# A change to a kernel

A Trainium2 kernel in raw Bass for eight cores. Each change is traced through the code before it is run; then its result is given, and at the end why.

## The inputs

The reference program's inputs, by name, type and shape, before any split over the cores:

~~~text
L0_attn_x: float32 [4, 2048, 2048]
L0_attn_W_qkv: float32 [2048, 6144]
L0_attn_W_o: float32 [2048, 2048]
L0_ffn_W: float32 [2048, 2048]
L0_ffn_bias: float32 [2048]
L0_ffn_rw1: float32 [64, 2048]
L0_ffn_rb1: float32 [64]
L0_ffn_rw2: float32 [32, 64]
L0_ffn_rb2: float32 [32]
L0_ffn_A: float32 [16, 16, 2048]
L0_ffn_B: float32 [16, 2048, 16]
L0_ffn_gates: float32 [16]
~~~

## The kernel

This version passes the check below. Parts that the changes do not touch are left out, as marked.

~~~python
import numpy as np
from contextlib import ExitStack
import concourse.bass as bass
import concourse.mybir as mybir
from concourse.bass_utils import run_bass_kernel_spmd
F32 = mybir.dt.float32
AF = mybir.ActivationFunctionType
ALU = mybir.AluOpType
AX = mybir.AxisListType
D = 2048
H = 16
DH = 128
S = 2048
NB = 4
OWN = 1024
NSLOT = 8
BLOCKS = [list(range(0, 32, 2)), list(range(1, 32, 2))]
SQRT_DH = float(np.sqrt(np.float64(DH)))
INV_SQRT_DH = 1.0 / SQRT_DH
SLOPES = [2.0 ** (-8.0 / (h + 1)) for h in range(H)]
EPS = 1e-5
NEG_BIG = -1e30
D3 = 3 * D
QX, KX, VX = "q", "k", "v"
PASSES = [
# ... lines 26 to 44 left out
NPASS = len(PASSES)
NPAIR = 4 * NPASS
RES = []
for _p in range(NPASS):
    RES.append(RES[-1] + (PASSES[_p][2] != PASSES[_p - 1][2]) if _p else 0)
NRES = RES[-1] + 1
RES_PASS = [RES.index(_r) for _r in range(NRES)]
ROLE = [dict(A11=0, A12=1, A21=2, A22=3, S1=4, S2=5, S4=6, spare0=7, spare1=8)]
# ... lines 53 to 56 left out
def puts_out(p):
    return PASSES[p][5] not in ("M1", "M2")
SUM_PAIR = ([1 + 2 * n // 3 for n in range(32)] + [24 + 3 * n // 2 for n in range(16)])
def set_tiles(what, e, n):
    return sum(1 for m in range(16 * what, min(n + 1, 16 * what + 16)) if m % 3 == e)
OUT_BEFORE = [4 * sum(puts_out(_q) for _q in range(_p)) for _p in range(NPASS + 1)]
def step_chunks(t):
    lo = 64 * t
    mid = 512 + 32 * t
    return [(lo, mid), (mid, 1024)] if lo < 512 else [(lo, 1024)]
def value_chunks(t):
    lo = 64 * t
    return [(lo, 512), (512, 1024)] if lo < 512 else [(lo, 1024)]
FPAIRS = ([(0, "wo", j) for j in range(8)] + [(1, "wo", j) for j in range(8)] +
          [(2, "a", 0)] + [(2, "w", j) for j in range(8)] +
          [(3, "a", 0)] + [(3, "w", j) for j in range(8)])
NF = len(FPAIRS)
FIRST_OF = [0, 8, 16, 25]
LAST_OF = [7, 15, 24, 33]
def bp_loads(u):
    return sum(1 for v in range(u + 1) if FPAIRS[v][1] == "w" and v % 2 == u % 2)
# ... lines 78 to 80 left out
CHH = CH0[-1]
def build_program():
    nc = bass.Bass("TRN2", target_bir_lowering=False)
    xT = nc.dram_tensor("xT", [D, S], F32, kind="ExternalInput")
    xblk = nc.dram_tensor("xblk", [16, 4, 128, 512], F32, kind="ExternalInput")
    wkblk = nc.dram_tensor("wkblk", [16, 4, 128, 512], F32, kind="ExternalInput")
    wqblk = nc.dram_tensor("wqblk", [16, 4, 128, 512], F32, kind="ExternalInput")
    wv = nc.dram_tensor("wv", [D, D], F32, kind="ExternalInput")
    woblk = nc.dram_tensor("woblk", [16, 2, 128, 1024], F32, kind="ExternalInput")
    wblk = nc.dram_tensor("wblk", [16, 2, 128, 1024], F32, kind="ExternalInput")
    ablk = nc.dram_tensor("ablk", [2, 2, 128, 1024], F32, kind="ExternalInput")
    biascd = nc.dram_tensor("biascd", [128, 16], F32, kind="ExternalInput")
    rw1T = nc.dram_tensor("rw1T", [D, 64], F32, kind="ExternalInput")
    rb1d = nc.dram_tensor("rb1d", [64], F32, kind="ExternalInput")
    rw2T16 = nc.dram_tensor("rw2T16", [64, 16], F32, kind="ExternalInput")
    rb2d = nc.dram_tensor("rb2d", [16], F32, kind="ExternalInput")
    gatesd = nc.dram_tensor("gatesd", [16], F32, kind="ExternalInput")
    bPblk = nc.dram_tensor("bPblk", [8, 128, 512], F32, kind="ExternalInput")
    ehotd = nc.dram_tensor("ehotd", [16, 256], F32, kind="ExternalInput")
    posd = nc.dram_tensor("posd", [128, 1024], F32, kind="ExternalInput")
    identd = nc.dram_tensor("identd", [128, 128], F32, kind="ExternalInput")
    outd = nc.dram_tensor("out", [D, OWN], F32, kind="ExternalOutput")
    q_hbm = nc.dram_tensor("q_hbm", [D, OWN], F32)
    k_hbm = nc.dram_tensor("k_hbm", [D, S], F32)
    v_hbm = nc.dram_tensor("v_hbm", [S, D], F32)
    xsum = nc.dram_tensor("xsum", [4, 1024, 1024], F32)
    wvsum = nc.dram_tensor("wvsum", [4, 1024, 1024], F32)
    wksum = nc.dram_tensor("wksum", [4, 8, 2, 128, 512], F32)
    def dap(t, offset, dims):
        return bass.AP(t, offset, dims)
    with ExitStack() as g:
        base = (nc.sbuf_base + 63) // 64 * 64
        def at(name, offset, cols, rows=128):
            return nc.alloc_sbuf_tensor_at(name, [rows, cols], F32, offset=base + offset)
        def sem(name):
            return g.enter_context(nc.semaphore(name))
        banks = [g.enter_context(nc.psum_tensor(f"bank{i}", [128, 512], F32))
                 for i in range(8)]
        R = ([at(f"R{i}", 8192 * i, 2048) for i in range(8)] + [at("R8", 176128, 2048)])
        M = dict(M1=at("M1", 65536, 8192), M2=at("M2", 98304, 8192))
# ... lines 121 to 136 left out
        ident_sb = at("ident_sb", 188416, 128)
        ones_sb = at("ones_sb", 188928, 128)
# ... lines 139 to 160 left out
        Y = at("Y", 57344, 16 * 1024)
# ... lines 162 to 171 left out
        X1 = at("X1", 24576, 16 * 512)
# ... lines 173 to 178 left out
        acs = at("acs", 9216, 512)
        acq = at("acq", 11264, 512)
        sq = [at(f"sq{i}", 13312 + 2048 * i, 512) for i in range(2)]
        mbc = at("mbc", 17408, 512)
        rbc = at("rbc", 19456, 512)
        vt1 = at("vt1", 21504, 512)
# ... lines 185 to 188 left out
        negd = at("negd", 23552, 128)
        vt2 = at("vt2", 184320, 512)
# ... lines 191 to 227 left out
        s_rw1, s_out, s_outp = sem("s_rw1"), sem("s_out"), sem("s_outp")
        s_f1, s_f2, s_f3, s_f4 = sem("s_f1"), sem("s_f2"), sem("s_f3"), sem("s_f4")
        s_f5, s_f6, s_f7 = sem("s_f5"), sem("s_f6"), sem("s_f7")
        s_fp1, s_fu2, s_fw5 = sem("s_fp1"), sem("s_fu2"), sem("s_fw5")
        s_fc11, s_fc12, s_fc21, s_fc22 = (sem("s_fc11"), sem("s_fc12"), sem("s_fc21"),
                                          sem("s_fc22"))
        s_fT1, s_fT2, s_fT3, s_fT4 = sem("s_fT1"), sem("s_fT2"), sem("s_fT3"), sem("s_fT4")
        s_eye = sem("s_eye")
        s_S0 = sem("s_S0")
        s_fS = sem("s_fS")
        s_hx = sem("s_hx")
        s_sq, s_acs, s_acq = sem("s_sq"), sem("s_acs"), sem("s_acq")
        s_stat, s_ln, s_lnv, s_sqrt = sem("s_stat"), sem("s_ln"), sem("s_lnv"), sem("s_sqrt")
        s_rbc, s_cen, s_nrm = sem("s_rbc"), sem("s_cen"), sem("s_nrm")
        s_neg, s_cps, s_lt, s_tail = sem("s_neg"), sem("s_cps"), sem("s_lt"), sem("s_tail")
        s_hmm, s_hid, s_lg, s_rv, s_dm, s_e2 = (sem("s_hmm"), sem("s_hid"), sem("s_lg"), sem("s_rv"),
                                              sem("s_dm"), sem("s_e2"))
        s_cf1, s_cf, s_ct, s_ctev, s_ce, s_ceev = (sem("s_cf1"), sem("s_cf"), sem("s_ct"), sem("s_ctev"), sem("s_ce"),
                                            sem("s_ceev"))
        s_wxa, s_wd = sem("s_wxa"), sem("s_wd")
        def wait_proj_done(e):
            e.wait_ge(s_P4, NPAIR)
            e.wait_ge(s_c11, NPAIR)
            e.wait_ge(s_c12, NPAIR)
            e.wait_ge(s_c21, NPAIR)
            e.wait_ge(s_c22, NPAIR)
        def wait_sums(e, what):
            for i in range(3):
                e.wait_ge(s_bst[what][i], 64 * set_tiles(what, i, 47))
        def wait_stored(e, passes):
            for i in range(4):
                e.wait_ge(s_st[i], 64 * passes)
        def wait_attn_done(e):
            e.wait_ge(s_pv, 256)
            e.wait_ge(s_exp, 16 * CHH)
            e.wait_ge(s_den, 32)
            e.wait_ge(s_yn, 32)
        block = g.enter_context(nc.Block())
        @block.sync
        def _(sp):
# ... lines 268 to 322 left out
            def load_constants():
                sp.dma_start(out=ident_sb[:, :], in_=identd.ap()[:, :]).then_inc(s_cst, 16)
                sp.dma_start(out=rb1_sb[0:64, 0:1], in_=dap(rb1d, 0, [[1, 64], [1, 1]])).then_inc(s_cst, 16)
                sp.dma_start(out=dap(rb2_bc, 0, [[64, 128], [16, 4], [1, 16]]),
                             in_=dap(rb2d, 0, [[0, 128], [0, 4], [1, 16]])).then_inc(s_cst, 16)
                sp.dma_start(out=dap(gates_bc, 0, [[64, 128], [16, 4], [1, 16]]),
                             in_=dap(gatesd, 0, [[0, 128], [0, 4], [1, 16]])).then_inc(s_cst, 16)
                sp.dma_start(out=bias_v[:, :], in_=biascd.ap()[:, :]).then_inc(s_cst, 16)
                sp.dma_start(out=rw2_sb[:, :], in_=dap(rw2T16, 0, [[16, 64], [1, 16]])).then_inc(s_cst, 16)
                sp.dma_start(out=ehot_sb[:, :], in_=ehotd.ap()[:, :]).then_inc(s_cst, 16)
# ... lines 333 to 368 left out
            def load_fblock(buf, sem_, u, blk_hi, row_hi):
                ps, kind, j = FPAIRS[u]
                src, b = ((ablk, blk_hi) if kind == "a" else
                          (woblk if kind == "wo" else wblk, j + 8 * blk_hi))
                sp.dma_start(out=buf[:, :],
                             in_=dap(src, (b * 2 + row_hi) * 128 * 1024,
                                     [[1024, 128], [1, 1024]])).then_inc(sem_, 16)
            def load_xst(u):
                ps, kind, j = FPAIRS[u]
                sp.dma_start(out=dap(xst, 0, [[1024, 128], [512, 2], [1, 512]]),
                             in_=dap(xT, j * 128 * S + 512 * ps,
                                     [[S, 128], [8 * 128 * S, 2], [1, 512]])).then_inc(s_xst, 16)
            def load_bp(u):
                ps, kind, j = FPAIRS[u]
                sp.dma_start(out=bP_sb[u % 2][:, :],
                             in_=dap(bPblk, j * 128 * 512, [[512, 128], [1, 512]])
                             ).then_inc(s_bp[u % 2], 16)
# ... lines 386 to 412 left out
                if more:
                    sp.wait_ge(s_fT1, u + 1)
                    load_fblock(fb11, s_fb11, u + 1, 0, 0)
                    sp.wait_ge(s_f2, u + 1)
                    sp.wait_ge(s_fT4, u + 1)
                    load_fblock(fb21, s_fb21, u + 1, 0, 1)
                if u < 15:
                    sp.wait_ge(s_hx, 3 * u + 3)
                    sp.wait_ge(s_fc11, u + 1)
                    load_xst(u + 1)
                if u + 2 < NF:
                    sp.wait_ge(s_f7, u + 1)
                    load_fblock(fb12[u % 2], s_fb12[u % 2], u + 2, 1, 0)
                    sp.wait_ge(s_f3, u + 1)
                    load_fblock(fb22[u % 2], s_fb22[u % 2], u + 2, 1, 1)
            for b, count in [(6, 2), (8, 4), (10, 6), (0, 7), (2, 8), (4, 9), (12, 11), (14, 13)]:
                sp.wait_ge(s_tail, count)
                sp.dma_start(out=dap(outd, b * 128 * OWN + 512,
                                     [[OWN, 128], [128 * OWN, 2], [1, 512]]),
                             in_=dap(X1, b * 512, [[8192, 128], [512, 2], [1, 512]])
                             ).then_inc(s_out, 16)
            sp.wait_ge(s_out, 16 * 8)
        @block.tensor
        def _(pe):
            def product(bank, lhs, rhs, first, done):
                for c in range(4):
                    mm = pe.matmul(bank[:, 0:512], lhs[:, c * 128:(c + 1) * 128],
                                   rhs[:, c * 512:(c + 1) * 512],
                                   start=(first and c == 0), stop=(c == 3),
                                   skip_group_check=not first)
                    if c == 3:
                        mm.then_inc(done, 1)
            def keep_busy(n):
                for _ in range(n):
                    pe.matmul(banks[7][:, 0:128], ones_sb[:, :], ones_sb[:, :], start=True, stop=True)
            pe.wait_ge(s_ini, 1)
            keep_busy(24)
            for gi in range(NPAIR):
# ... lines 451 to 453 left out
                def first_p1():
                    pe.wait_ge(s_A11, 16 * (r + 1))
                    pe.wait_ge(s_b11, 16 * (gi + 1))
                    if gi >= 2:
                        pe.wait_ge(s_c11, gi - 1)
                    product(ba, b11, R[role["A11"]], True, s_P1)
                def then_p2():
                    pe.wait_ge(s_A12, 16 * (r + 1))
                    pe.wait_ge(s_b21, 16 * (gi + 1))
                    pe.wait_ge(s_p1, gi + 1)
                    product(ba, b21, R[role["A12"]], False, s_P2)
                def first_p6():
# ... lines 466 to 468 left out
                    if gi == 0:
                        for c in range(4):
# ... lines 471 to 477 left out
                            if c == 3:
                                mm.then_inc(s_P6, 1)
                    else:
                        pe.wait_ge(s_S, 4 * r + 2)
# ... lines 482 to 505 left out
            def scores(T):
                n, t = T // 16, T % 16
                p = n % 2
                for k, (lo, hi) in enumerate(step_chunks(t)):
                    c = n * CHH + CH0[t] + k
                    if c >= 3:
                        pe.wait_ge(s_add, c - 2)
                    pe.matmul(banks[c % 3][:, 0:hi - lo],
                              Kh[p][:, t * 128:t * 128 + 128],
                              qh[p][:, lo:hi], start=True, stop=True).then_inc(s_smm, 1)
            def values(T):
                n, t = T // 16, T % 16
                p = n % 2
                for lo, hi in value_chunks(t):
                    half = lo // 512
                    pe.wait_ge(s_exp, n * CHH + (CH0[t + 1] if half else CH0[t] + 1))
                    mm = pe.matmul(banks[3 + 2 * p + half][:, lo - 512 * half: hi - 512 * half],
                                   Vh[p][:, t * 128:t * 128 + 128],
                                   pt_sb[T % 4][:, lo:hi],
                                   start=(t == 0), stop=(t == (7 if half == 0 else 15)))
                    if half == 1:
                        mm.then_inc(s_pv, 1)
            def denominator(n, half):
                if half == 0:
                    pe.wait_ge(s_ac0, n + 1)
                    pe.wait_ge(s_acc, 15 * n + 7)
                    if n >= 1:
                        pe.wait_ge(s_rc, 8 * n)
                else:
                    pe.wait_ge(s_acc, 15 * n + 15)
                    pe.wait_ge(s_rc, 8 * n + 4)
                pe.matmul(banks[7][:, 0:512], ones_sb[:, :],
                          acc[n % 2][:, 512 * half: 512 * half + 512],
                          start=True, stop=True).then_inc(s_den, 1)
            for T in range(256):
                n, t = T // 16, T % 16
# ... lines 542 to 564 left out
            def quarter(ps, t_hi, d_hi, c):
                b = 8 * d_hi + c
                if ps == 2:
                    return X1[:, b * 512 + 256 * t_hi: b * 512 + 256 * t_hi + 256]
                o = b * 1024 + (512 if ps == 1 else 0) + 256 * t_hi
                return Y[:, o:o + 256]
            def product_a(bank, lhs, ps, t_hi, d_hi, first, done):
                for c in range(8):
                    mm = pe.matmul(bank[:, 0:256], lhs[:, c * 128:(c + 1) * 128],
                                   quarter(ps, t_hi, d_hi, c),
                                   start=(first and c == 0), stop=(c == 7),
                                   skip_group_check=not first)
                    if c == 7 and done is not None:
                        mm.then_inc(done, 1)
            def product_s(bank, lhs, rhs, first, done):
                for c in range(8):
                    mm = pe.matmul(bank[:, 0:256], lhs[:, c * 128:(c + 1) * 128],
                                   rhs[:, c * 256:(c + 1) * 256],
                                   start=(first and c == 0), stop=(c == 7),
                                   skip_group_check=not first)
                    if c == 7 and done is not None:
                        mm.then_inc(done, 1)
            def delta(bank, par, blk_hi, rhs, width, off, done):
                for c in range(2):
                    mm = pe.matmul(bank[:, 0:256],
                                   bP_sb[par][:, c * 256 + blk_hi * 128: c * 256 + blk_hi * 128 + 128],
                                   rhs[:, c * width + off: c * width + off + 256],
                                   start=False, stop=(c == 1), skip_group_check=True)
                    if c == 1:
                        mm.then_inc(done, 1)
            def stats(k):
                pe.wait_ge(s_acs, 15 * k + 15)
                pe.wait_ge(s_acq, 15 * k + 15)
                if k >= 1:
                    pe.wait_ge(s_ceev, 2 * min(k, 2))
                    pe.wait_ge(s_ln, 10 * k)
                pe.matmul(banks[6][:, 0:512], ones_sb[:, :], acs[:, :],
                          start=True, stop=True).then_inc(s_stat, 1)
                pe.matmul(banks[7][:, 0:512], ones_sb[:, :], acq[:, :],
                          start=True, stop=True).then_inc(s_stat, 1)
            def router_hidden(c):
                pe.wait_ge(s_nrm, 8 * c + 8)
                pe.wait_ge(s_rw1, 16)
                pe.wait_ge(s_lnv, c + 1)
                for b in range(16):
                    o = b * 1024 if c else b * 512
                    mm = pe.matmul(banks[6][0:64, 0:512], rw1_sb[:, b * 64:(b + 1) * 64],
                                   (Y if c else X1)[:, o:o + 512],
                                   start=(b == 0), stop=(b == 15))
                    if b == 15:
                        mm.then_inc(s_hmm, 1)
            def router_logits(c):
                pe.wait_ge(s_hid, c + 1)
                pe.wait_ge(s_lnv, c + 1)
                for i in range(4):
                    pe.matmul(banks[7][:, 16 * i:16 * i + 16], h_fm[:, 128 * i:128 * i + 128],
                              rw2_sb[:, :], start=True, stop=True).then_inc(s_lg, 1)
            def router_transpose(c):
                pe.wait_ge(s_cf, c + 1)
                for i in range(4):
                    pe.transpose(banks[6][0:16, 128 * i:128 * i + 128],
                                 coeff[:, 16 * i:16 * i + 16], ident_sb[:, :]).then_inc(s_ct, 1)
            def router_expand(c):
                pe.wait_ge(s_ctev, c + 1)
                for i in range(2):
                    pe.matmul(banks[7 - i][:, 0:512], ehot_sb[:, 128 * i:128 * i + 128],
                              coeffT[:, :], start=True, stop=True).then_inc(s_ce, 1)
            pe.wait_ge(s_cst, 112)
            pe.wait_ge(s_fb11, 16)
# ... lines 634 to 639 left out
            for u in range(NF):
# ... lines 641 to 649 left out
                if u == FIRST_OF[2]:
                    pe.wait_ge(s_nrm, 8)
                if u == FIRST_OF[3]:
                    pe.wait_ge(s_nrm, 16)
                if u >= 1:
                    pe.wait_ge(s_fb11, 16 * (u + 1))
# ... lines 656 to 692 left out
                    pe.wait_ge(s_wd, ps - 1)
                    delta(bc, par, 1, wd, 256, 0, s_f3)
                pe.wait_ge(s_fT4, u + 1)
                pe.wait_ge(s_fc22, u + 1)
                product_a(bb, ft4, ps, 1, 1, False, None if kind == "w" else s_f4)
                if kind == "w":
                    delta(bb, par, 0, xa, 512, 256, s_f4)
                if u in (12, 20):
                    router_hidden(ps - 1)
                if u in (13, 21):
                    router_logits(ps - 1)
                if u in (14, 22):
                    router_transpose(ps - 1)
                if u in (15, 23):
                    router_expand(0 if u == 15 else 1)
            pe.wait_ge(s_acq, 59)
            pe.wait_ge(s_ceev, 4)
            pe.wait_ge(s_ln, 30)
            pe.matmul(banks[7][:, 0:512], ones_sb[:, :], acq[:, :], start=True, stop=False)
            pe.wait_ge(s_acs, 60)
            pe.matmul(banks[6][:, 0:512], ones_sb[:, :], acs[:, :],
                      start=True, stop=True).then_inc(s_stat, 1)
            pe.wait_ge(s_sq, 64)
            pe.matmul(banks[7][:, 0:512], ones_sb[:, :], sq[1][:, :],
                      start=False, stop=True).then_inc(s_stat, 1)
            pe.wait_ge(s_neg, 1)
            pe.wait_ge(s_fc12, NF)
            pe.wait_ge(s_fc22, NF)
            for k in range(10):
                if k >= 6:
                    pe.wait_ge(s_tail, k - 5)
                pe.matmul(banks[k % 6][:, 0:512], ident_sb[:, :],
                          X1[:, (6 + k) * 512:(7 + k) * 512], start=True, stop=False)
                pe.matmul(banks[k % 6][:, 0:512], negd[:, :], acs[:, :],
                          start=False, stop=True).then_inc(s_cps, 1)
        @block.vector
        def _(ve):
            ve.memset(ones_sb[:, :], 1.0).then_inc(s_ini, 1)
            def sums_t123(gi):
                par = gi % 2
                if gi >= 1:
                    ve.wait_ge(s_P5, gi)
                    ve.wait_ge(s_P6, gi)
                ve.wait_ge(s_b11, 16 * (gi + 1))
                ve.wait_ge(s_b12[par], 16 * (gi // 2 + 1))
                ve.tensor_sub(t1[:, :], b12[par][:, :], b11[:, :]).then_inc(s_T1, 1)
                ve.wait_ge(s_b22[par], 16 * (gi // 2 + 1))
                ve.wait_ge(s_T1, gi + 1)
                ve.tensor_sub(t2[:, :], b22[par][:, :], t1[:, :]).then_inc(s_T2, 1)
                ve.tensor_sub(b12[par][:, :], b22[par][:, :], b12[par][:, :]).then_inc(s_T3, 1)
            def sum_t4(gi):
                if gi >= 1:
                    ve.wait_ge(s_P4, gi)
                ve.wait_ge(s_b21, 16 * (gi + 1))
                ve.wait_ge(s_T2, gi + 1)
                ve.tensor_sub(t4[:, :], b21[:, :], t2[:, :]).then_inc(s_T4, 1)
# ... lines 749 to 767 left out
            def tile(m, b, t_hi):
                return M[m][:, b * 1024 + 512 * t_hi: b * 1024 + 512 * t_hi + 512]
            def whole(m, b):
                return M[m][:, b * 1024: b * 1024 + 1024]
# ... lines 772 to 827 left out
                def dest(k, b, t_hi):
                    if to in ("M1", "M2"):
                        return tile(to, b, t_hi)
                    if both:
                        return tile("M1", b, t_hi)
                    if out:
                        ve.wait_ge(s_st[k], 16 * out)
                    return stg[k][:, :]
# ... lines 836 to 900 left out
            def recip(n, k):
                half, c0 = k // 4, 128 * (k % 4)
                ve.wait_ge(s_den, 2 * n + half + 1)
                if k == 0 and n >= 1:
                    ve.wait_ge(s_yn, 2 * n)
                if k == 4:
                    ve.wait_ge(s_yn, 2 * n + 1)
                ve.reciprocal(rc_sb[:, c0:c0 + 128], banks[7][:, c0:c0 + 128]).then_inc(s_rc, 1)
            def normalise(n, half):
                ve.wait_ge(s_pv, 16 * n + 8 * half + 8)
                ve.wait_ge(s_rc, 8 * n + 4 * half + 4)
                y0 = n * 1024 + 512 * half
                ve.tensor_mul(Y[:, y0:y0 + 512], banks[3 + 2 * (n % 2) + half][:, 0:512],
                              rc_sb[:, :]).then_inc(s_yn, 1)
            def operand(ps, t_hi, d_hi, b0, nb):
                b = 8 * d_hi + b0
                if ps == 2:
                    return dap(X1, b * 512 + 256 * t_hi, [[8192, 128], [512, nb], [1, 256]])
                return dap(Y, b * 1024 + (512 if ps == 1 else 0) + 256 * t_hi,
                           [[16384, 128], [1024, nb], [1, 256]])
            def part(t, b0, nb):
                return dap(t, b0 * 256, [[2048, 128], [256, nb], [1, 256]])
# ... lines 923 to 956 left out
            def fsum_t4(u):
                if u >= 1:
                    ve.wait_ge(s_f4, u)
                ve.wait_ge(s_fb21, 16 * (u + 1))
                ve.wait_ge(s_fT2, u + 1)
                ve.tensor_sub(ft4[:, :], fb21[:, :], ft2[:, :]).then_inc(s_fT4, 1)
            def result(ps, b, t_hi):
                if ps in (0, 3):
                    return X1[:, b * 512 + 256 * t_hi: b * 512 + 256 * t_hi + 256]
                o = b * 1024 + (512 if ps == 2 else 0) + 256 * t_hi
                return Y[:, o:o + 256]
            def chunk(k, b0, nb):
                if k in (0, 3):
                    return dap(X1, b0 * 512, [[8192, 128], [512, nb], [1, 512]])
                return dap(Y, b0 * 1024 + (512 if k == 2 else 0), [[16384, 128], [1024, nb], [1, 512]])
            def over_blocks(t, nb):
                return dap(t, 0, [[512, 128], [0, nb], [1, 512]])
            def ln_moments(k):
                ve.wait_ge(s_stat, 2 * k + 2)
                ve.tensor_scalar(mbc[:, :], banks[6][:, 0:512], 1.0 / D, None,
                                 ALU.mult).then_inc(s_ln, 1)
                ve.tensor_scalar(vt1[:, :], banks[7][:, 0:512], 1.0 / D, EPS,
                                 ALU.mult, ALU.add).then_inc(s_ln, 1)
                ve.wait_ge(s_ln, 10 * k + 1)
                ve.tensor_mul(vt2[:, :], mbc[:, :], mbc[:, :]).then_inc(s_ln, 1)
                ve.wait_ge(s_ln, 10 * k + 3)
                ve.tensor_sub(vt1[:, :], vt1[:, :], vt2[:, :]).then_inc(s_lnv, 1)
            def ln_recip(k):
                ve.wait_ge(s_sqrt, k + 1)
                if k >= 1:
                    ve.wait_ge(s_nrm, 8 * k)
                ve.reciprocal(rbc[:, :], vt2[:, :]).then_inc(s_ln, 1)
            def ln_newton(k):
                for it in range(2):
                    s0 = 10 * k + 4 + 3 * it
                    ve.wait_ge(s_ln, s0)
                    ve.tensor_mul(vt2[:, :], rbc[:, :], rbc[:, :]).then_inc(s_ln, 1)
                    ve.wait_ge(s_ln, s0 + 1)
                    ve.scalar_tensor_tensor(vt2[:, :], vt2[:, :], -0.5, vt1[:, :],
                                            ALU.mult, ALU.mult).then_inc(s_ln, 1)
                    ve.wait_ge(s_ln, s0 + 2)
                    ve.scalar_tensor_tensor(rbc[:, :], vt2[:, :], 1.5, rbc[:, :],
                                            ALU.add, ALU.mult).then_inc(s_ln, 1)
            def centre_scale(k, q):
                if q == 0:
                    ve.wait_ge(s_ln, 10 * k + 10)
                ve.tensor_sub(chunk(k, 2 * q, 2), chunk(k, 2 * q, 2),
                              over_blocks(mbc, 2)).then_inc(s_cen, 1)
                ve.wait_ge(s_cen, 8 * k + q + 1)
                ve.tensor_mul(chunk(k, 2 * q, 2), chunk(k, 2 * q, 2),
                              over_blocks(rbc, 2)).then_inc(s_nrm, 1)
            def tiles(t):
                return dap(t, 0, [[64, 128], [16, 4], [1, 16]])
            def per_tile(t):
                return dap(t, 0, [[4, 128], [1, 4], [0, 16]])
# ... lines 1012 to 1080 left out
            for u in range(NF):
# ... lines 1082 to 1096 left out
                else:
                    ve.wait_ge(s_fp1, u + 1)
                    ve.scalar_tensor_tensor(fu2[par][:, :], bb[:, 0:256], bias_hi, fp1[par][:, :],
                                            ALU.add, ALU.add).then_inc(s_fu2, 1)
                if kind == "wo":
                    ve.wait_ge(s_xst, 16 * (u + 1))
# ... lines 1103 to 1120 left out
                else:
                    ve.scalar_tensor_tensor(fw5[par][:, :], bc[:, 0:256], bias_hi, fp1[par][:, :],
                                            ALU.add, ALU.add).then_inc(s_fw5, 1)
                if switch:
                    if ps >= 1:
                        ve.wait_ge(s_nrm, 8 * ps)
                    ve.tensor_add(part(fs1, 0, 8), operand(ps + 1, 1, 0, 0, 8),
                                  operand(ps + 1, 1, 1, 0, 8)).then_inc(s_fS, 1)
# ... lines 1129 to 1165 left out
                else:
                    ve.scalar_tensor_tensor(result(ps, j, 1), bb[:, 0:256], bias_lo, fp1[par][:, :],
                                            ALU.add, ALU.add).then_inc(s_fc21, 1)
                if switch:
                    if ps >= 1:
# ... lines 1171 to 1177 left out
                if u in (9, 17, 26):
                    ln_newton(ps - 1)
                if u in (10, 18, 27):
                    centre_scale(ps - 1, 1)
                    centre_scale(ps - 1, 2)
                if u in (11, 19, 28):
                    centre_scale(ps - 1, 5)
                if u in (13, 21):
                    top_two(ps - 1)
                if u == 26:
                    ve.memset(negd[:, :], -1.0 / D).then_inc(s_neg, 1)
            ve.wait_ge(s_acs, 59)
            ve.wait_ge(s_fc11, NF)
            ve.wait_ge(s_fc21, NF)
            ve.tensor_add(acs[:, :], acs[:, :], X1[:, 7 * 512:8 * 512]).then_inc(s_acs, 1)
            ve.wait_ge(s_stat, 8)
            ve.wait_ge(s_sqrt, 4)
            ve.scalar_tensor_tensor(vt1[:, :], banks[7][:, 0:512], 1.0 / D, vt2[:, :],
                                    ALU.mult, ALU.subtract).then_inc(s_lt, 1)
            ve.wait_ge(s_lt, 1)
            ve.tensor_scalar(vt1[:, :], vt1[:, :], EPS, None, ALU.add).then_inc(s_lnv, 1)
            ve.tensor_scalar(mbc[:, :], banks[6][:, 0:512], 1.0 / D, None,
                             ALU.mult).then_inc(s_lt, 1)
            ve.wait_ge(s_sqrt, 5)
            ve.wait_ge(s_nrm, 24)
            ve.reciprocal(rbc[:, :], vt2[:, :]).then_inc(s_lt, 1)
            for it in range(2):
                ve.wait_ge(s_lt, 3 + 3 * it)
                ve.tensor_mul(vt2[:, :], rbc[:, :], rbc[:, :]).then_inc(s_lt, 1)
                ve.wait_ge(s_lt, 4 + 3 * it)
                ve.scalar_tensor_tensor(vt2[:, :], vt2[:, :], -0.5, vt1[:, :],
                                        ALU.mult, ALU.mult).then_inc(s_lt, 1)
                ve.wait_ge(s_lt, 5 + 3 * it)
                ve.scalar_tensor_tensor(rbc[:, :], vt2[:, :], 1.5, rbc[:, :],
                                        ALU.add, ALU.mult).then_inc(s_lt, 1)
            ve.wait_ge(s_lt, 9)
            def scaled(k):
                ve.wait_ge(s_cps, k + 1)
                ve.tensor_mul(X1[:, (6 + k) * 512:(7 + k) * 512], banks[k % 6][:, 0:512],
                              rbc[:, :]).then_inc(s_tail, 1)
            for k in range(6):
                scaled(k)
            ve.wait_ge(s_sq, 64)
            for q in range(3):
                ve.tensor_sub(chunk(3, 2 * q, 2), chunk(3, 2 * q, 2),
                              over_blocks(mbc, 2)).then_inc(s_cen, 1)
                ve.wait_ge(s_cen, 25 + q)
                ve.tensor_mul(chunk(3, 2 * q, 2), chunk(3, 2 * q, 2),
                              over_blocks(rbc, 2)).then_inc(s_tail, 1)
            for k in range(6, 10):
                scaled(k)
        @block.scalar
        def _(ac):
            def first_block(buf, sem_, blk_hi, d_hi):
                ac.dma_start(out=buf[:, :],
                             in_=dap(wqblk, (4 * blk_hi * 4 + d_hi) * 128 * 512, [[512, 128], [1, 512]])
                             ).then_inc(sem_, 16)
            first_block(b11, s_b11, 0, 0)
            first_block(b12[0], s_b12[0], 1, 0)
            first_block(b22[0], s_b22[0], 1, 1)
            ac.wait_ge(s_ini, 1)
            ac.copy(p1[1][:, 0:128], ones_sb[:, :]).then_inc(s_warm, 1)
            ac.wait_ge(s_A11, 16)
            first_block(b21, s_b21, 0, 1)
            def store(gi, k, done, count):
                p, j = gi // 4, gi % 4
                proj, product, to = PASSES[p][0], PASSES[p][1], PASSES[p][5]
# ... lines 1245 to 1251 left out
                else:
                    dst = dap(v_hbm, b * 128 * D + t, [[D, 128], [1, 512]])
                ac.wait_ge(done, count)
                ac.dma_start(out=dst, in_=stg[k][:, :]).then_inc(s_st[k], 16)
            for gi in range(NPAIR):
# ... lines 1257 to 1261 left out
                elif gi == 1:
                    ac.wait_ge(s_warm, 1)
                ac.copy(p1[par][:, :], banks[3 * par][:, 0:512]).then_inc(s_p1, 1)
                if gi and PASSES[(gi - 1) // 4][5] == "M1+out":
                    done = 16 * (PASSES[(gi - 1) // 4][0] == VX) + 4 * ((gi - 1) % 4)
# ... lines 1267 to 1274 left out
            for T in range(256):
# ... lines 1276 to 1281 left out
                for k, (lo, hi) in enumerate(step_chunks(t)):
                    c = n * CHH + CH0[t] + k
                    ac.wait_ge(s_add, c + 1)
                    ac.activation(pt_sb[T % 4][:, lo:hi], st_sb[c % 3][:, 0:hi - lo],
                                  AF.Exp, scale=INV_SQRT_DH).then_inc(s_exp, 1)
            for u in range(NF):
                ps, kind, j = FPAIRS[u]
                par = u % 2
                ba = banks[3 * par]
                def square(b, i, half):
                    o = b * 512 if ps in (0, 3) else b * 1024 + (512 if ps == 2 else 0)
                    src = X1 if ps in (0, 3) else Y
                    if i == 1:
                        ac.wait_ge(s_acq, 15 * ps + 1)
                    elif i >= 2:
                        ac.wait_ge(s_acq, 15 * ps + 2 * (i - 1) + half)
                    elif ps >= 1:
                        ac.wait_ge(s_acq, 15 * ps - 1 + half)
                    ac.activation(sq[half][:, :], src[:, o:o + 512], AF.Square).then_inc(s_sq, 1)
                ac.wait_ge(s_f1, u + 1)
                if u == 0:
                    ac.wait_ge(s_add, 16 * CHH)
                if u >= 2:
                    ac.wait_ge(s_fc21, u - 1)
                    ac.wait_ge(s_hx, 3 * min(u - 1, 16))
                ac.copy(fp1[par][:, :], ba[:, 0:256]).then_inc(s_fp1, 1)
                if u in (9, 17, 26):
                    ac.wait_ge(s_lnv, ps)
                    ac.activation(vt2[:, :], vt1[:, :], AF.Sqrt).then_inc(s_sqrt, 1)
                if kind == "a":
                    ac.wait_ge(s_f2, u + 1)
                    if ps == 3:
                        ac.wait_ge(s_f4, u)
                    ac.copy(xa[:, 0:256], ba[:, 0:256]).then_inc(s_fc11, 1)
                if kind == "w":
                    ac.wait_ge(s_f2, u + 1)
                    o = j * 1024 + 512 if ps == 2 else j * 512
                    ac.activation((Y if ps == 2 else X1)[:, o:o + 256], ba[:, 0:256], AF.Identity,
                                  bias=bias_v[:, j:j + 1], scale=1.0).then_inc(s_fc11, 1)
                if u == 0:
                    wait_attn_done(ac)
# ... lines 1323 to 1329 left out
                if u in (12, 20):
                    ac.wait_ge(s_hmm, ps)
                    ac.activation(h_fm[:, :], banks[6][0:64, 0:512], AF.Silu,
                                  bias=rb1_sb[0:64, :], scale=1.0).then_inc(s_hid, 1)
                if u in (13, 21):
                    ac.wait_ge(s_dm, ps)
                    ac.activation(e2s[:, :], dms[:, :], AF.Exp).then_inc(s_e2, 1)
                if u in (14, 22):
                    ac.wait_ge(s_ct, 4 * ps)
                    ac.copy(coeffT[:, :], banks[6][0:16, 0:512]).then_inc(s_ctev, 1)
                if u in (15, 23):
                    c = 0 if u == 15 else 1
                    for i in range(2):
                        ac.wait_ge(s_ce, 2 * c + i + 1)
                        ac.copy(cexp[:, 512 * i:512 * i + 512],
                                banks[7 - i][:, 0:512]).then_inc(s_ceev, 1)
            ac.wait_ge(s_stat, 7)
            ac.activation(vt2[:, :], banks[6][:, 0:512], AF.Square, scale=1.0 / D).then_inc(s_sqrt, 1)
            ac.wait_ge(s_lnv, 4)
            ac.activation(vt2[:, :], vt1[:, :], AF.Sqrt).then_inc(s_sqrt, 1)
        @block.gpsimd
        def _(gp):
            def load_tile(n):
                what, e, i, c = n // 16, n % 3, (n % 16) // 2, n % 2
                if n >= 3:
                    gp.wait_ge(s_bst[(n - 3) // 16][e], 64 * set_tiles((n - 3) // 16, e, n - 3))
                for k, (t_hi, d_hi) in enumerate([(0, 0), (0, 1), (1, 0), (1, 1)]):
                    if what == 1:
                        src = dap(wkblk, ((8 * t_hi + i) * 4 + 2 * d_hi + c) * 128 * 512,
                                  [[512, 128], [1, 512]])
                    else:
                        src = dap(wv if what else xT,
                                  (8 * d_hi + i) * 128 * 2048 + 1024 * t_hi + 512 * c,
                                  [[2048, 128], [1, 512]])
                    gp.dma_start(out=qd[e][k][:, :], in_=src).then_inc(s_bl[e], 16)
            def store_tile(n):
                what, e, i, c = n // 16, n % 3, (n % 16) // 2, n % 2
                gp.wait_ge(s_ba, 4 * n + 4)
                for k in range(4):
                    held = ((3, 0, 2, 1), (0, 3, 2, 1), (3, 0, 2, 1))[what][k]
                    if what == 1:
                        dst = dap(wksum, ((k * 8 + i) * 2 + c) * 128 * 512, [[512, 128], [1, 512]])
                    else:
                        dst = dap(wvsum if what else xsum, (k * 1024 + i * 128) * 1024 + 512 * c,
                                  [[1024, 128], [1, 512]])
                    gp.dma_start(out=dst, in_=qd[e][held][:, :]).then_inc(s_bst[what][e], 16)
# ... lines 1376 to 1400 left out
            def rows(ps, b):
                if ps in (0, 3):
                    return X1[:, b * 512: b * 512 + 512]
                o = b * 1024 + (512 if ps == 2 else 0)
                return Y[:, o:o + 512]
            def chunk(k, b0, nb):
                if k in (0, 3):
                    return dap(X1, b0 * 512, [[8192, 128], [512, nb], [1, 512]])
                return dap(Y, b0 * 1024 + (512 if k == 2 else 0), [[16384, 128], [1024, nb], [1, 512]])
            def store_first(q):
                gp.wait_ge(s_nrm, 16 + 2 * q + 2)
                gp.dma_start(out=dap(outd, 4 * q * 128 * OWN, [[OWN, 128], [128 * OWN, 4], [1, 512]]),
                             in_=chunk(2, 4 * q, 4)).then_inc(s_outp, 16)
            for u in range(NF):
                ps, kind, j = FPAIRS[u]
# ... lines 1416 to 1437 left out
                if j == 0:
                    gp.wait_ge(s_fc11, u + 1)
                    gp.wait_ge(s_fc21, u + 1)
                    gp.wait_ge(s_sq, 2 * (8 * ps + j) + 2)
                    if ps >= 1:
                        gp.wait_ge(s_stat, 2 * ps)
                    gp.tensor_add(acs[:, :], rows(ps, 0), rows(ps, 8)).then_inc(s_acs, 1)
                    gp.tensor_add(acq[:, :], sq[0][:, :], sq[1][:, :]).then_inc(s_acq, 1)
                else:
                    gp.wait_ge(s_acs, n - 1)
                    gp.tensor_add(acs[:, :], acs[:, :], rows(ps, j + 8)).then_inc(s_acs, 1)
                    gp.wait_ge(s_sq, 2 * (8 * ps + j) + 1)
                    gp.wait_ge(s_acq, n - 1)
                    gp.tensor_add(acq[:, :], acq[:, :], sq[0][:, :]).then_inc(s_acq, 1)
                    if u == NF - 1:
                        break
                    gp.wait_ge(s_fc11, u + 1)
                    gp.wait_ge(s_fc21, u + 1)
                    gp.wait_ge(s_acs, n)
                    gp.tensor_add(acs[:, :], acs[:, :], rows(ps, j)).then_inc(s_acs, 1)
                    gp.wait_ge(s_sq, 2 * (8 * ps + j) + 2)
                    gp.wait_ge(s_acq, n)
                    gp.tensor_add(acq[:, :], acq[:, :], sq[1][:, :]).then_inc(s_acq, 1)
            gp.wait_ge(s_outp, 16 * 4)
    return nc
_NC_CACHE = []
def _positions(r):
    p = np.arange(64)[:, None]
    x = np.arange(1024)[None, :]
    s, j = x // 64, x % 64
    own = (p - j - 128 * s).astype(np.float32)
    own = np.where((s == 0) & (p > j), np.float32(NEG_BIG), own)
    oth = (p - j - 128 * s + 64 * (1 - 2 * r)).astype(np.float32)
    if r == 0:
        oth = np.where(s == 0, np.float32(NEG_BIG), oth)
    return np.ascontiguousarray(np.concatenate([own, oth], axis=0).astype(np.float32))
def _blocks(w):
    n = w.shape[1] // 128
    return np.ascontiguousarray(
        w.reshape(2, 8, 128, n, 128).transpose(3, 0, 2, 1, 4).reshape(n, 2, 128, 1024))
def _quarters(w):
    return np.ascontiguousarray(
        w.reshape(4, 4, 128, 16, 128).transpose(3, 0, 2, 1, 4).reshape(16, 4, 128, 512))
# ... lines 1481 to 1529 left out
~~~

## The check

Each version is built for the chip and then run in the instruction-level simulator with its race detector on. The run must end, and the outputs must be finite and agree with the reference within bounds. A version can fail by a data race, a semaphore race, a deadlock, NaN or inf, wrong values, a read of memory that it has not written, or a refusal by the build. The simulator fills memory that was never written with NaN and refuses most reads of bytes that still belong to an earlier tile.

## Change 1, to the kernel above

~~~diff
--- before.py
+++ after.py
@@ -240,6 +240,8 @@
         s_stat, s_ln, s_lnv, s_sqrt = sem("s_stat"), sem("s_ln"), sem("s_lnv"), sem("s_sqrt")
         s_rbc, s_cen, s_nrm = sem("s_rbc"), sem("s_cen"), sem("s_nrm")
         s_neg, s_cps, s_lt, s_tail = sem("s_neg"), sem("s_cps"), sem("s_lt"), sem("s_tail")
+        s_tk, s_mb, s_dg, s_rs, s_rb = (sem("s_tk"), sem("s_mb"), sem("s_dg"), sem("s_rs"),
+                                        sem("s_rb"))
         s_hmm, s_hid, s_lg, s_rv, s_dm, s_e2 = (sem("s_hmm"), sem("s_hid"), sem("s_lg"), sem("s_rv"),
                                               sem("s_dm"), sem("s_e2"))
         s_cf1, s_cf, s_ct, s_ctev, s_ce, s_ceev = (sem("s_cf1"), sem("s_cf"), sem("s_ct"), sem("s_ctev"), sem("s_ce"),
@@ -425,7 +427,7 @@
                     load_fblock(fb12[u % 2], s_fb12[u % 2], u + 2, 1, 0)
                     sp.wait_ge(s_f3, u + 1)
                     load_fblock(fb22[u % 2], s_fb22[u % 2], u + 2, 1, 1)
-            for b, count in [(6, 2), (8, 4), (10, 6), (0, 7), (2, 8), (4, 9), (12, 11), (14, 13)]:
+            for b, count in [(0, 2), (2, 4), (4, 6), (8, 8), (10, 10), (6, 12), (12, 14), (14, 16)]:
                 sp.wait_ge(s_tail, count)
                 sp.dma_start(out=dap(outd, b * 128 * OWN + 512,
                                      [[OWN, 128], [128 * OWN, 2], [1, 512]]),
@@ -705,26 +707,40 @@
                     router_transpose(ps - 1)
                 if u in (15, 23):
                     router_expand(0 if u == 15 else 1)
-            pe.wait_ge(s_acq, 59)
             pe.wait_ge(s_ceev, 4)
             pe.wait_ge(s_ln, 30)
-            pe.matmul(banks[7][:, 0:512], ones_sb[:, :], acq[:, :], start=True, stop=False)
-            pe.wait_ge(s_acs, 60)
-            pe.matmul(banks[6][:, 0:512], ones_sb[:, :], acs[:, :],
-                      start=True, stop=True).then_inc(s_stat, 1)
-            pe.wait_ge(s_sq, 64)
-            pe.matmul(banks[7][:, 0:512], ones_sb[:, :], sq[1][:, :],
-                      start=False, stop=True).then_inc(s_stat, 1)
             pe.wait_ge(s_neg, 1)
             pe.wait_ge(s_fc12, NF)
             pe.wait_ge(s_fc22, NF)
-            for k in range(10):
-                if k >= 6:
-                    pe.wait_ge(s_tail, k - 5)
-                pe.matmul(banks[k % 6][:, 0:512], ident_sb[:, :],
-                          X1[:, (6 + k) * 512:(7 + k) * 512], start=True, stop=False)
-                pe.matmul(banks[k % 6][:, 0:512], negd[:, :], acs[:, :],
+            pe.wait_ge(s_acs, 60)
+            pe.matmul(banks[5][:, 0:512], negd[:, :], acs[:, :],
+                      start=True, stop=True).then_inc(s_stat, 1)
+            for i in range(4):
+                mm = pe.matmul(banks[6][:, 16 * i:16 * i + 16], acs[:, 128 * i:128 * i + 128],
+                               ones_sb[:, 0:16], start=True, stop=True)
+            mm.then_inc(s_tk, 1)
+            pe.wait_ge(s_acq, 60)
+            for i in range(4):
+                mm = pe.matmul(banks[7][:, 16 * i:16 * i + 16], acq[:, 128 * i:128 * i + 128],
+                               ones_sb[:, 0:16], start=True, stop=True)
+            mm.then_inc(s_tk, 1)
+            def centred(k):
+                bank = banks[(0, 1, 2, 3, 4, 7, 5, 0)[k]]
+                pe.matmul(bank[:, 0:512], ident_sb[:, :],
+                          X1[:, (8 + k) * 512:(9 + k) * 512], start=True, stop=False)
+                pe.matmul(bank[:, 0:512], negd[:, :], acs[:, :],
                           start=False, stop=True).then_inc(s_cps, 1)
+            centred(0)
+            centred(1)
+            pe.wait_ge(s_dg, 1)
+            pe.matmul(banks[6][:, 0:512], ones_sb[:, :], vt2[:, :],
+                      start=True, stop=True).then_inc(s_rs, 1)
+            for k in range(2, 6):
+                centred(k)
+            pe.wait_ge(s_mb, 1)
+            centred(6)
+            pe.wait_ge(s_tail, 7)
+            centred(7)
         @block.vector
         def _(ve):
             ve.memset(ones_sb[:, :], 1.0).then_inc(s_ini, 1)
@@ -1190,41 +1206,59 @@
             ve.wait_ge(s_fc11, NF)
             ve.wait_ge(s_fc21, NF)
             ve.tensor_add(acs[:, :], acs[:, :], X1[:, 7 * 512:8 * 512]).then_inc(s_acs, 1)
-            ve.wait_ge(s_stat, 8)
-            ve.wait_ge(s_sqrt, 4)
-            ve.scalar_tensor_tensor(vt1[:, :], banks[7][:, 0:512], 1.0 / D, vt2[:, :],
-                                    ALU.mult, ALU.subtract).then_inc(s_lt, 1)
-            ve.wait_ge(s_lt, 1)
-            ve.tensor_scalar(vt1[:, :], vt1[:, :], EPS, None, ALU.add).then_inc(s_lnv, 1)
-            ve.tensor_scalar(mbc[:, :], banks[6][:, 0:512], 1.0 / D, None,
-                             ALU.mult).then_inc(s_lt, 1)
-            ve.wait_ge(s_sqrt, 5)
-            ve.wait_ge(s_nrm, 24)
-            ve.reciprocal(rbc[:, :], vt2[:, :]).then_inc(s_lt, 1)
-            for it in range(2):
-                ve.wait_ge(s_lt, 3 + 3 * it)
-                ve.tensor_mul(vt2[:, :], rbc[:, :], rbc[:, :]).then_inc(s_lt, 1)
-                ve.wait_ge(s_lt, 4 + 3 * it)
-                ve.scalar_tensor_tensor(vt2[:, :], vt2[:, :], -0.5, vt1[:, :],
-                                        ALU.mult, ALU.mult).then_inc(s_lt, 1)
-                ve.wait_ge(s_lt, 5 + 3 * it)
-                ve.scalar_tensor_tensor(rbc[:, :], vt2[:, :], 1.5, rbc[:, :],
-                                        ALU.add, ALU.mult).then_inc(s_lt, 1)
-            ve.wait_ge(s_lt, 9)
+            ve.wait_ge(s_acq, 59)
+            ve.wait_ge(s_sq, 64)
+            ve.tensor_add(acq[:, :], acq[:, :], sq[1][:, :]).then_inc(s_acq, 1)
+            tm, tq, tv, ts, tr, tx = (vt1[:, 64 * i:64 * i + 64] for i in range(6))
+            def centre_last(q):
+                ve.tensor_add(chunk(3, 2 * q, 2), chunk(3, 2 * q, 2),
+                              over_blocks(mbc, 2)).then_inc(s_cen, 1)
+            def scale_last(b):
+                ve.wait_ge(s_cen, 25 + b // 2)
+                ve.tensor_mul(X1[:, b * 512:b * 512 + 512], banks[6][:, 0:512],
+                              X1[:, b * 512:b * 512 + 512]).then_inc(s_tail, 1)
             def scaled(k):
                 ve.wait_ge(s_cps, k + 1)
-                ve.tensor_mul(X1[:, (6 + k) * 512:(7 + k) * 512], banks[k % 6][:, 0:512],
+                ve.tensor_mul(X1[:, (8 + k) * 512:(9 + k) * 512],
+                              banks[(0, 1, 2, 3, 4, 7, 5, 0)[k]][:, 0:512],
                               rbc[:, :]).then_inc(s_tail, 1)
-            for k in range(6):
+            ve.wait_ge(s_mb, 1)
+            centre_last(0)
+            ve.wait_ge(s_tk, 1)
+            ve.tensor_scalar(tm, banks[6][:, 0:64], 1.0 / D, None, ALU.mult).then_inc(s_lt, 1)
+            ve.wait_ge(s_lt, 1)
+            ve.tensor_mul(tq, tm, tm).then_inc(s_lt, 1)
+            centre_last(1)
+            ve.wait_ge(s_tk, 2)
+            ve.wait_ge(s_lt, 2)
+            ve.scalar_tensor_tensor(tv, banks[7][:, 0:64], 1.0 / D, tq,
+                                    ALU.mult, ALU.subtract).then_inc(s_lt, 1)
+            ve.wait_ge(s_lt, 3)
+            ve.tensor_scalar(tv, tv, EPS, None, ALU.add).then_inc(s_lnv, 1)
+            ve.wait_ge(s_sqrt, 4)
+            ve.reciprocal(tr, ts).then_inc(s_lt, 1)
+            for it in range(2):
+                ve.wait_ge(s_lt, 4 + 3 * it)
+                ve.tensor_mul(tx, tr, tr).then_inc(s_lt, 1)
+                ve.wait_ge(s_lt, 5 + 3 * it)
+                ve.scalar_tensor_tensor(tx, tx, -0.5, tv, ALU.mult, ALU.mult).then_inc(s_lt, 1)
+                ve.wait_ge(s_lt, 6 + 3 * it)
+                ve.scalar_tensor_tensor(tr, tx, 1.5, tr, ALU.add, ALU.mult).then_inc(s_lt, 1)
+            ve.wait_ge(s_lt, 10)
+            ve.tensor_mul(dap(vt2, 0, [[512, 128], [128, 4], [1, 128]]),
+                          dap(ident_sb, 0, [[128, 128], [0, 4], [1, 128]]),
+                          dap(vt1, 256, [[512, 128], [16, 4], [0, 128]])).then_inc(s_dg, 1)
+            centre_last(2)
+            ve.wait_ge(s_rs, 1)
+            for b in range(6):
+                scale_last(b)
+            ve.wait_ge(s_rb, 1)
+            for k in range(4):
                 scaled(k)
-            ve.wait_ge(s_sq, 64)
-            for q in range(3):
-                ve.tensor_sub(chunk(3, 2 * q, 2), chunk(3, 2 * q, 2),
-                              over_blocks(mbc, 2)).then_inc(s_cen, 1)
-                ve.wait_ge(s_cen, 25 + q)
-                ve.tensor_mul(chunk(3, 2 * q, 2), chunk(3, 2 * q, 2),
-                              over_blocks(rbc, 2)).then_inc(s_tail, 1)
-            for k in range(6, 10):
+            centre_last(3)
+            scale_last(6)
+            scale_last(7)
+            for k in range(4, 8):
                 scaled(k)
         @block.scalar
         def _(ac):
@@ -1344,9 +1378,13 @@
                         ac.copy(cexp[:, 512 * i:512 * i + 512],
                                 banks[7 - i][:, 0:512]).then_inc(s_ceev, 1)
             ac.wait_ge(s_stat, 7)
-            ac.activation(vt2[:, :], banks[6][:, 0:512], AF.Square, scale=1.0 / D).then_inc(s_sqrt, 1)
+            ac.wait_ge(s_cen, 24)
+            ac.copy(mbc[:, :], banks[5][:, 0:512]).then_inc(s_mb, 1)
             ac.wait_ge(s_lnv, 4)
-            ac.activation(vt2[:, :], vt1[:, :], AF.Sqrt).then_inc(s_sqrt, 1)
+            ac.activation(vt1[:, 192:256], vt1[:, 128:192], AF.Sqrt).then_inc(s_sqrt, 1)
+            ac.wait_ge(s_rs, 1)
+            ac.wait_ge(s_nrm, 24)
+            ac.copy(rbc[:, :], banks[6][:, 0:512]).then_inc(s_rb, 1)
         @block.gpsimd
         def _(gp):
             def load_tile(n):
~~~

### Trace

1. Hunks in order.
- Hunk 1: new semaphores `s_tk`, `s_mb`, `s_dg`, `s_rs`, `s_rb`.
- Hunk 2: order and `s_tail` counts of the output stores from `X1`.
- Hunk 3 (PE tail): negative mean into `banks[5]`; per-token sums into `banks[6]` and `banks[7]` columns 0:64; `centred(k)` for blocks 8..15 in banks 0,1,2,3,4,7,5,0; rstd broadcast into `banks[6]` from `vt2`. The wait `s_sq` 64 leaves PE.
- Hunk 4 (DVE tail): last `acq` add, statistics in slices of `vt1`, diagonal into `vt2`, `centre_last`, `scale_last` reading `banks[6]`, `scaled` reading `rbc`. The waits `s_stat` 8, `s_sqrt` 5 and `s_nrm` 24 leave DVE.
- Hunk 5 (ACT tail): `mbc` from `banks[5]`, Sqrt on `vt1` slices, `rbc` from `banks[6]`.

2. Counts before the tail. Three calls of `stats`, `ln_moments` and the in-loop Sqrt give `s_stat` 6, `s_lnv` 3, `s_sqrt` 3; `s_cen` and `s_nrm` stand at 24. GpSimd leaves `s_acs` and `s_acq` at 59 through the `break` at `u == NF - 1`. DVE brings both to 60. The `banks[5]` matmul makes `s_stat` 7, which matches `ac.wait_ge(s_stat, 7)`. `s_lt` runs: `tm` 1, `tq` 2, `tv` 3, reciprocal 4, Newton 5..10, matching the waits 4+3·it .. 6+3·it and 10. The EPS add makes `s_lnv` 4 and the ACT Sqrt makes `s_sqrt` 4. All waits are reachable.

3. Can the tail deadlock? Chain: DVE `s_acs` 60 → PE `s_stat` 7 → ACT `s_mb` → DVE `centre_last(0)`; DVE `s_acq` 60 is issued before `ve.wait_ge(s_mb, 1)`, so PE reaches `s_tk` 2 → DVE `s_lnv` 4 → ACT `s_sqrt` 4 → DVE `s_dg` → PE `s_rs` → ACT `s_rb`. `pe.wait_ge(s_tail, 7)` needs `scaled(0)`, which needs `s_cps` 1 and `s_rb` 1, both earlier. `scaled(7)` needs `s_cps` 8 from `centred(7)`. No cycle forms.

4. Store counts. `s_tail` goes: blocks 0..5 give 1..6; `scaled(0..3)`, blocks 8..11, give 7..10; blocks 6 and 7 give 11 and 12; blocks 12..15 give 13..16. The pairs (0,2), (2,4), (4,6), (8,8), (10,10), (6,12), (12,14), (14,16) each match. Only DVE increments `s_tail`.

5. Values. `acs[:, 128i:128i+128]` as the stationary operand against `ones_sb[:, 0:16]` puts the sum of token 128i+p on partition p, columns 16i..16i+15. `tr` is `vt1[:, 256:320]`, and `dap(vt1, 256, [[512,128],[16,4],[0,128]])` reads column 256+16i, the rstd of token 128i+p. Multiplied by `ident_sb` it gives a diagonal in `vt2`; ones times `vt2` broadcasts it over the partitions. `mbc` now holds minus the mean, and `centre_last` adds it. `scale_last(b)` waits `s_cen` 25+b//2, which is `centre_last(b//2)`: 25 for b=0, 27 for b=5, 28 for b=6 and 7. Each `start=True` on `banks[6]` clears written-bits only, so the four 16-column results survive. Each DVE op has at most one PSUM input. The arithmetic holds.

6. Is the ACT write of `mbc` ordered? Earlier readers are `centre_scale` (closed by `s_cen` 24) and `ln_moments`, which DVE ran before. DVE reads it after `s_mb` 1. `rbc` is written after `s_nrm` 24 and read after `s_rb` 1.

7. Do the in-place writes of `X1` blocks 0..7 overtake their readers? `centre_last(0)` follows `s_sq` 64 (all squares done) and `s_acs` 59. Block 7 was read by DVE's own `acs` add, whose completion reaches DVE through `s_stat` → `s_mb`. Blocks 8..15 are read by PE in `centred(k)` and overwritten after `s_cps` k+1. PE's first read follows `s_fc12`/`s_fc22` at NF; which semaphore covers each quarter lies in left-out lines.

8. Bank reuse on PE.
- `banks[5]` first write: after `s_fc12`, `s_fc22` NF and `s_acs` 60, which carries `s_fc11` and `s_fc21` NF. `centred(6)` rewrites it after `pe.wait_ge(s_mb, 1)`.
- `banks[6]` rstd write: DVE's `tm` read completed at `s_lt` 1, before `s_dg`, which PE waits on.
- `banks[7]` in `centred(5)`: DVE's `tv` read completed at `s_lt` 3, also ahead of `s_dg`.
- `banks[0]` in `centred(7)`: `s_tail` 7 is `scaled(0)`, the reader of bank 0.
- `vt2` diagonal: its last readers are DVE's Newton ops and reciprocal from k=2, behind `s_ln` 30 through PE's `s_tk`.
These reuses are each held by a wait.

9. `banks[6]` after the rstd matmul. One increment, `.then_inc(s_rs, 1)`, releases two engines:
- DVE: `ve.wait_ge(s_rs, 1)` then `scale_last(0..5)`, each `tensor_mul(..., banks[6][:, 0:512], ...)`.
- ACT: `ac.wait_ge(s_rs, 1)`, `ac.wait_ge(s_nrm, 24)`, then `ac.copy(rbc[:, :], banks[6][:, 0:512])`.

Is anything ordering the two reads? `s_nrm` reached 24 during the loop, long before the tail, so it holds nothing back. ACT does not wait on `s_tail`. DVE's `ve.wait_ge(s_rb, 1)` stands after the `for b in range(6)` loop, so it orders only `scale_last(6)` and `scale_last(7)`. The other wait in `scale_last`, `s_cen`, is DVE's own. Both reads cover all 128 partitions and all 512 columns of the same bank. The Trainium skill, page "PSUM — Partial Sum Buffer", states that two engines on the same bank and quadrant at once raise `PSUM_COLLISION`, a ScalarE read against a VectorE read included, and that colliding readers mostly get wrong data. The ACT copy and `scale_last(0..5)` are unordered on every schedule, and they start from the same semaphore value, so they overlap in time as well. This is a PSUM bank conflict.

10. The removed block, for contrast with step 9: the old ACT Square of `banks[6]` incremented `s_sqrt` to 4, and DVE passed `ve.wait_ge(s_sqrt, 4)` before its own `banks[6]` read for `mbc`. That wait kept ACT and DVE apart on the bank; the new code has no counterpart for six of its eight reads.

11. Remaining places. `tm` reads `banks[6]` while PE writes `banks[7]`, and ACT reads `banks[5]` while PE writes `banks[6]`: different banks. `tq` reads `tm` after `s_lt` 1; the write of `vt1` slices follows the k=2 readers through `s_ln` 30 and `s_tk`. `ts` is written by ACT and read after `s_sqrt` 4. Five semaphores are added; the total cannot be formed from the printed lines. No SBUF is added.

12. Weighing. Counts, values and bank reuses close, and no deadlock appears. The one open fault is the unordered pair of ACT and DVE reads of `banks[6]` after `s_rs` 1, present on every schedule. A pass would need the race detector to accept read-against-read on one bank. The forecast is a data race in the form of a PSUM bank conflict.

Verdict before the run: it fails with a data race (chance of passing: 15 in 100).

### Result

The version failed with a data race.

~~~text
PsumBankConflict: PSUM bank conflict (core 0): DVE READ(bank6) and the earlier Activation READ(bank6) both use PSUM bank 6, partitions 0-31, and nothing orders them: the earlier instruction is Activation instruction #753 and engine DVE is only synchronized with Activation instructions through #752.
Prior Instruction I-18289 : ACT TensorCopy out=[dt.float32@rbc_149_set:[[512, 128], [1, 512]]] in=[dt.float32@bank6_set:[[512, 128], [1, 512]]]  update:S[s_rb]++1
Current Instruction I-15958 : DVE TensorTensor out=[dt.float32@X1_134_set:[[8192, 128], [1, 512]]] in=[dt.float32@bank6_set:[[512, 128], [1, 512]], dt.float32@X1_134_set:[[8192, 128], [1, 512]]] op=AluOpType.mult  update:S[s_tail]++1
~~~

## Trying a fix

Step 9 found this fault: Activation instruction #753 is the `rbc` copy from bank 6, the DVE multiply into `X1` is a `scale_last` read, and DVE stands only at #752 because `ve.wait_ge(s_rb, 1)` follows the loop. Moving that wait ahead supplies the order without a new count.

~~~diff
--- before.py
+++ after.py
@@ -1251,7 +1251,7 @@
             centre_last(2)
             ve.wait_ge(s_rs, 1)
+            ve.wait_ge(s_rb, 1)
             for b in range(6):
                 scale_last(b)
-            ve.wait_ge(s_rb, 1)
             for k in range(4):
                 scaled(k)
~~~

The copy increments `s_rb` at completion, so all eight `scale_last` reads of bank 6 now follow it. The copy needs only `s_rs` 1 and `s_nrm` 24, both independent of `s_tail`, so no cycle forms, and every `s_tail` count stays as it was. The remaining risk is a second fault hidden by this one, in the order of the bank reuses or in values; the printed waits appear to cover those. Chance of passing: 88 in 100.

The patched version passed the check.

The pass confirms that ordering all `scale_last` reads after ACT's copy removes the conflict, and that no second fault shows; the patched version was not run on a chip. The patch cures the fault and gives up running six of those reads beside the copy. The forecast's "needs only `s_rs` 1 and `s_nrm` 24" omits ACT's earlier waits on `s_stat` 7, `s_cen` 24 and `s_lnv` 4, none tied to `s_tail`. An ACT wait on `s_tail` 6 before the copy was another place.

## Why change 1 failed

Two engines may not use one PSUM bank and quadrant unordered, reads against reads included; the race detector enforces it, and the Trainium skill, page "PSUM — Partial Sum Buffer", states it. Before the change, `ve.wait_ge(s_sqrt, 4)` kept DVE's tail read of `banks[6]` behind ACT's. By that page a chip would be harmed too: such an overlap raises `PSUM_COLLISION` with status 1004 and mostly gives wrong data (not run on a chip here).

The trace in hindsight. Step 9 decided it, and step 3's chain holds for the patched version too, since ACT's `rbc` copy, which increments `s_rb`, never waits on `s_tail`. Step 9's words that the reads "overlap in time as well" do not follow from the shared semaphore value, because DVE may still be in `centre_last(2)` when `s_rs` reaches 1; the fault needs only the missing order. Step 7 rested on left-out lines for which semaphore covers each quarter of `X1`, and step 2 on the left-out call sites of `stats` and `ln_moments`; the pass bears both out. The message settles the doubt of step 12: the race detector refuses read against read on one bank. Reaching the kernel's tail shows that the build took the five semaphores of step 11.

To carry over. When a change lets two of TensorE, ScalarE and VectorE access PSUM with nothing between them, as when one matmul's semaphore releases both ScalarE and VectorE, check whether both touch the same bank and quadrant, even only to read. For each such pair of accesses, the later one must be ordered, directly or through other engines, behind the completion of the earlier one.
